# A change to a kernel

A Trainium2 kernel in raw Bass. Each change is traced through the code before it is run; then its result is given, and at the end why.

## The inputs

From the reference program:

~~~python
kernel_name = 'mk_flamingo_gated_d2_seqx_r4_7173f2'
~~~

The reference program's inputs, by name, type and shape:

~~~text
x: float32 [16, 128, 256]
ctx_1024: float32 [16, 128, 256]
mask_Bx1xS2_bk0: bool [16, 1, 128]
g_xattn: float32 [2]
g_ffn: float32 [2]
L0_ffn_Wg: float32 [256, 8]
L0_ffn_W_in: float32 [8, 256, 1024]
L0_ffn_W_out: float32 [8, 512, 256]
L1_xattn_Wq: float32 [256, 256]
L1_xattn_bq: float32 [256]
L1_xattn_Wk: float32 [256, 256]
L1_xattn_bk: float32 [256]
L1_xattn_Wv: float32 [256, 256]
L1_xattn_bv: float32 [256]
L1_ffn_gate_w: float32 [8, 256]
L1_ffn_w1: float32 [8, 256, 1024]
L1_ffn_w2: float32 [8, 1024, 256]
~~~

## The kernel

This version passes the check below. Parts that the changes do not touch are left out, as marked.

~~~python
import math
from contextlib import ExitStack
import numpy as np
import concourse.bass as bass
from concourse import mybir
ALU = mybir.AluOpType
ACT = mybir.ActivationFunctionType
AX = mybir.AxisListType
F32 = mybir.dt.float32
F32R = mybir.dt.float32r
BF16 = mybir.dt.bfloat16
F16 = mybir.dt.float16
# ... lines 13 to 15 left out
P = 128
NB, S, D = 16, 128, 256
T = NB * S
DC = D // P
E, K = 8, 2
QB = 4
NQ = NB // QB
QN = QB * P
NG = K * NB
F0 = 512
F1 = 1024
CAP = math.ceil(K * T / E * 1.25)
CT = CAP // P
# ... lines 29 to 33 left out
NA = max(TILES0, 2 * PAIRS1)
SLOTS1 = 4
GROUPS = 4
HALF = CAP // 2
FB0 = F0 // P
FB1 = F1 // P
PIECES = 4
# ... lines 41 to 44 left out
WIN = DC * 2 * F0
WOUT0 = F0 // P * D
WOUT1 = F1 // P * D
SCALE = 1.0 / math.sqrt(D)
# ... lines 49 to 57 left out
MAP_PARTS = 4
MAP_BLOCKS = 2
# ... lines 60 to 79 left out
def build(nc, x, ctxt, mask, g_xattn, g_ffn, wg0, w_in, w_out, wq, bq, wk, bk, wvT, wv, bvc, bv, wg1T, w1, w2, cf_d, out):
    with ExitStack() as ctx:
        def sb(name, shape, dt=F32):
            return ctx.enter_context(nc.sbuf_tensor(name, shape, dt))
        def sem(name):
            return ctx.enter_context(nc.semaphore(name))
        xn_rows = [nc.dram_tensor(f"xn_rows{layer}", [T, width], F32) for layer, width in ((0, D), (1, DG))]
        y_rows = nc.dram_tensor("y_rows", [K * T + NA * P, D], F32)
# ... lines 88 to 91 left out
        xs = sb("xs", [P, NB, D])
        cx = sb("cx", [P, NB, D])
        cT_all = sb("cT_all", [P, DC, T])
        vv = sb("vv", [P, NB, D])
        xn = sb("xn", [P, 2, QB, D])
        xT = sb("xT", [P, DC, QN])
        h1 = flat(cT_all[:, :, :])[:, 0:GROUPS * 512]
# ... lines 99 to 102 left out
        xhi, xlo = (sb(n, [P, DC, CAP], F32R) for n in ("xhi", "xlo"))
        hhi, hlo = (sb(n, [P, FB0 * CAP], F32R) for n in ("hhi", "hlo"))
        mask_at = flat(cx[:, 0:QB, :]).bitcast(BF16)
        qT = flat(cx[:, 2 * QB:3 * QB, :]).rearrange("p (c n) -> p c n", c=DC)
# ... lines 107 to 113 stand in the diff
        bqbk = sb("bqbk", [P, DC])
        q_bias = sb("q_bias", [P, DC])
# ... lines 116 to 122 stand in the diff
        tg = sb("tg", [P, 4])
        tg2 = sb("tg2", [P, 1])
        sums = sb("sums", [P, 2, QB])
        stats = sb("stats", [P, QB, 6])
        mv = sb("mv", [P, 1 + 3 * NQ, QB, 2])
        sd = sb("sd", [P, 1 + 3 * NQ, QB])
        lnv = sb("lnv", [P, 1 + 3 * NQ, QB])
        rstd = sb("rstd", [P, 1 + 3 * NQ, QB])
        nmr = sb("nmr", [P, 1 + 3 * NQ, QB])
# ... lines 132 to 152 left out
        gates = sb("gates", [P, NG])
# ... lines 154 to 163 left out
        def context_at(q):
            return cT_all[:, :, q * QN:(q + 1) * QN]
# ... lines 166 to 173 left out
        PA, PB, PC, PD = psum("PA"), psum("PB"), psum("PC"), psum("PD")
# ... lines 175 to 177 left out
        wvg_psum = PA[:, 0, 0:(DC + 1) * E]
        def c(name):
            return cf[:, CF[name][0]:CF[name][1]]
        ident, decay = c("ident"), c("decay")
        before, ones_b = (cb[:, a:b] for a, b in (CB["before"], CB["ones"]))
# ... lines 183 to 188 left out
        def pair_at(x, pair):
            at = tiles_of(pair)
# ... lines 191 to 194 left out
        def place(n, q):
            return 1 + (n - 1) * NQ + q if n else 0
        def xn3(q):
            return 1 - q % 2
        def yk(q, k):
            return ((ys[:, 0:QB, :], ys[:, QB:2 * QB, :]),
                    (xg[:, 2 * CT - QB:2 * CT, :], ring[:, 0:QB * D].rearrange("p (b d) -> p b d", b=QB)))[q % 2][k]
        cf_in, cb_ready, g_in, small_in, mask_in = (sem(n) for n in (
            "cf_in", "cb_ready", "g_in", "small_in", "mask_in"))
        x_in = [sem(f"x_in{q}") for q in range(NQ)]
        ctx_in = [sem(f"ctx_in{q}") for q in range(NQ)]
        zero_ready, zero_out = sem("zero_ready"), sem("zero_out")
        sq_ready, ret_done, ret_used = sem("sq_ready"), sem("ret_done"), sem("ret_used")
        evac_ready, evac_done = sem("evac_ready"), sem("evac_done")
        v_ready = sem("v_ready")
        a_done, row_read = sem("a_done"), sem("row_read")
        wv_in, wg_ready, x1_ready, vg_done, vg_ready = (sem(n) for n in (
            "wv_in", "wg_ready", "x1_ready", "vg_done", "vg_ready"))
        var_ready, sd_ready = sem("var_ready"), sem("sd_ready")
        mean_ready, square_ready = sem("mean_ready"), sem("square_ready")
        ln_ready, root2_ready = sem("ln_ready"), sem("root2_ready")
        coef_ready, xn0_ready, wide_ready, pad_ready = (sem(n) for n in (
            "coef_ready", "xn0_ready", "wide_ready", "pad_ready"))
        xn_ready, lg_done, lg_used, tanh_ready = (sem(n) for n in (
            "xn_ready", "lg_done", "lg_used", "tanh_ready"))
# ... lines 220 to 227 left out
        win_in, wout_in = [[sem(f"{n}{layer}") for layer in (0, 1)] for n in ("win_in", "wout_in")]
        win_hi, win_lo, wout_hi, wout_lo = [[sem(f"{n}{layer}") for layer in (0, 1)] for n in (
            "win_hi", "win_lo", "wout_hi", "wout_lo")]
        g0_in = [sem(f"g0_in{s}") for s in range(2 * CT)]
        s0_out = [sem(f"s0_out{s}") for s in range(2 * CT)]
        xt0_done, xt0_hi, xt0_lo, hid0_done, gelu_done, hid0_used, h0_hi, h0_lo = (sem(n) for n in (
# ... lines 234 to 239 stand in the diff
        sc_done, sc_ready, exp_done, pv_done, pv_used = (sem(n) for n in (
            "sc_done", "sc_ready", "exp_done", "pv_done", "pv_used"))
        first_ready, chosen_ready, apart_ready = sem("first_ready"), sem("chosen_ready"), sem("apart_ready")
        tab_ready, base_out, gate_out = sem("tab_ready"), sem("base_out"), sem("gate_out")
# ... lines 244 to 252 left out
        EV1 = {at: k + 1 for k, at in enumerate((
            ("cT", 0), ("v", 0), ("xT", 0), ("s", 0), ("w", 0), ("xT", 1), ("xT", 2), ("xT", 3), ("wv", 0),
            ("cT", 1), ("v", 1), ("cT", 2), ("cT", 3), ("v", 2), ("v", 3)))}
# ... lines 256 to 262 stand in the diff
            return context_at(NQ - 1) if q % 2 else xT[:, :, :]
# ... lines 264 to 270 stand in the diff
                if 0 <= q < NQ:
                    EV2[n, q] = len(EV2) + 1
        VAR, COEF, XN = {}, {}, {}
        for t in range(NQ + 2):
            for order, norms in ((VAR, ((0, t), (1, t - 1))), (COEF, ((1, t - 2), (0, t))), (XN, ((1, t - 2),))):
# ... lines 276 to 283 left out
        def tiles(dram, row0, n):
            return dram[row0:row0 + n * P, :].rearrange("(b p) d -> p b d", p=P)
# ... lines 286 to 292 left out
        def piece_in(w, n):
# ... lines 294 to 308 left out
        def _(sp):
            for q in range(NQ):
                sp.dma_start(xs[:, q * QB:(q + 1) * QB, :],
                             x[q * QB:(q + 1) * QB].rearrange("b p d -> p b d")).then_inc(x_in[q], 16)
                if q == 0:
                    sp.dma_start(cf[:, :], cf_d).then_inc(cf_in, 16)
                sp.dma_start(cx[:, q * QB:(q + 1) * QB, :],
                             ctxt[q * QB:(q + 1) * QB].rearrange("b p d -> p b d")).then_inc(ctx_in[q], 16)
                if q == 0:
# ... lines 318 to 324 stand in the diff
                    for n, w in enumerate((wg0, wg1T)):
                        sp.dma_start(wg[:, n, :, 0:E], w.rearrange("(c p) e -> p c e", p=P)).then_inc(small_in, 16)
            sp.dma_start(wv_rows, wv.rearrange("(c p) d -> p c d", p=P)).then_inc(wv_in, 16)
            sp.dma_start(mask8[:, :], mask.rearrange("b o s -> (b o s)").partition_broadcast(P)).then_inc(mask_in, 16)
            def load(layer, wanted, first):
                src, n = ((w_in_v, w_out_v), (w1_v, w2_v))[layer][1 - first], (DC, (FB0, FB1)[layer])[1 - first]
                dst = raw[:, 0:WIN] if first else raw[:, WIN:WIN + (WOUT0, WOUT1)[layer]]
                sp.dma_start(dst.rearrange("p (c f) -> p c f", c=n), src[wanted])\
                    .then_inc((win_in if first else wout_in)[layer], 16)
            load(0, 0, False)
            sp.wait_ge(zero_ready, 1)
            for n in range(K * NQ):
                sp.dma_start(tiles(y_rows, n * QN, QB), ys[:, 0:QB, :]).then_inc(zero_out, 16)
            for q in range(NQ):
                if q == NQ - 1:
                    sp.wait_ge(ret_done, NQ)
                    load(0, 0, True)
                sp.wait_ge(xn_ready, XN[1, q])
                sp.dma_start(tiles(xn_rows[0], q * QN, QB), xn[:, q % 2]).then_inc(xn_out0[q % 2], 16)
            sp.wait_ge(xt0_done, PAIRS)
            for e in range(1, E):
                for hi, lo, first in ((win_hi[0], win_lo[0], True), (wout_hi[0], wout_lo[0], False)):
                    sp.wait_ge(hi, 2 * e)
                    sp.wait_ge(lo, 2 * e)
                    load(0, e, first)
# ... lines 350 to 362 stand in the diff
            for q in range(NQ):
                sp.wait_ge(pv_used, q + 1)
                sp.dma_start(tiles(out, q * QN, QB), xs[:, q * QB:(q + 1) * QB, :]).then_inc(base_out, 16)
                if q == NQ - 1:
                    sp.wait_ge(gate_rows_ready, 1)
                    sp.dma_start(tiles(xn_rows[1], 0, NB)[:, :, D:DG], gate_rows[:, :, :]).then_inc(gate_out, 16)
                sp.wait_ge(xn_ready, XN[3, q])
                sp.dma_start(tiles(xn_rows[1], q * QN, QB)[:, :, 0:D], xn[:, xn3(q)]).then_inc(xn_out1[xn3(q)], 16)
            sp.wait_ge(tab_ready, 1)
            with sp.Fori(0, PAIRS1) as j:
                changes = sp.value_load(tabi[0:1, TAB_LANDED, bass.ds(j, 1)], min_val=0, max_val=16 * (E + 1))
                with sp.If(changes > 0):
# ... lines 375 to 377 left out
                    for hi, lo, first in ((win_hi[1], win_lo[1], True), (wout_hi[1], wout_lo[1], False)):
                        sp.wait_ge(hi, need)
                        sp.wait_ge(lo, need)
                        load(1, e, first)
        @block.gpsimd
        def _(pool):
            pool.memset(ys[:, 0:QB, :], 0.0).then_inc(zero_ready, 1)
            for t in range(NQ):
# ... lines 386 to 390 left out
                if t == 0:
                    pool.wait_ge(cf_in, 16)
                    pool.wait_ge(small_in, 16 * 9)
                    pool.tensor_tensor(bqbk[:, :], bqk[:, 0, :], bqk[:, 1, :], ALU.mult).then_inc(wide_ready, 1)
                    for k in range(DC):
                        pool.tensor_tensor(bv_wide[:, k, :], c("ones"), bqk[:, 2, k:k + 1].broadcast_to([P, P]),
                                           ALU.mult).then_inc(wide_ready, 1)
            def value_bias(n):
                pool.wait_ge(evac_done, EV1["v", n // QB])
                ins = pool.tensor_tensor(vv[:, n, :], vv[:, n, :], bvb[:, :], ALU.add)
                if n % QB == QB - 1:
                    ins.then_inc(v_ready, 1)
            def gather0(e, behind=None):
                for t in range(CT):
                    s = (e % 2) * CT + t
                    if behind is not None:
                        pool.wait_ge(hid0_done, behind * STEPS0 + t + 2)
                    pool.indirect_dma_start(xg[:, s, :], None, xn_rows[0].ap(), bass.IndirectOffsetOnAxis(
                        ap=row_x[:, e % E * CT + t:e % E * CT + t + 1], axis=0)).then_inc(g0_in[s], 16)
                    if behind in (0, 1) and t < QB:
                        value_bias(behind * QB + t)
            def scatter0(e):
                for t in range(CT):
                    s = (e % 2) * CT + t
                    pool.wait_ge(y0_evac, 2 + e * CT + t + 1)
                    pool.indirect_dma_start(y_rows.ap(), bass.IndirectOffsetOnAxis(
                        ap=row_y[:, e * CT + t:e * CT + t + 1], axis=0), ys[:, s, :], None).then_inc(s0_out[s], 16)
                    if e >= 1:
                        pool.wait_ge(s0_out[s - CT if s >= CT else s + CT], 16 * ((e + 1) // 2))
                        pool.sem_inc(ys0_free, 1)
# ... lines 421 to 423 left out
            pool.wait_ge(zero_out, 16 * K * NQ)
# ... lines 425 to 432 left out
            def share(q):
                pool.wait_ge(y_in[q], 32)
                n = q * QB + QB - 1
                rows = [yk(q, k)[:, QB - 1, :] for k in range(K)]
                for k in range(K):
                    ins = pool.tensor_tensor(rows[k], rows[k], gates[:, k * NB + n:k * NB + n + 1]
                                             .broadcast_to([P, D]), ALU.mult)
                for k in range(K):
                    ins.then_inc(pool_chain, 1)
                    pool.wait_ge(pool_chain, (q - 1) * K + k + 1)
# ... lines 443 to 449 stand in the diff
            early, last = slice(0, NB - QB), slice(NB - QB, NB)
            pool.wait_ge(chosen_ready, 1)
            pool.tensor_tensor(rr[:, 0, early], top[:, early, 1], top[:, early, 0], ALU.subtract)\
                .then_inc(pool_chain, 1)
            pool.wait_ge(pool_chain, gate_step)
            for q in (NQ - 2, NQ - 1):
                m = place(3, q)
                pool.wait_ge(sd_ready, VAR[3, q])
                pool.tensor_tensor(nmr[:, m, :], mv[:, m, :, 0], rstd[:, m, :], ALU.mult).then_inc(coef_ready, 1)
# ... lines 459 to 475 left out
            def gate1(p):
                for j in (2 * p, 2 * p + 1):
                    at_row = xg1[j % SLOTS1]
                    pool.wait_ge(g1_in[j % SLOTS1], 16 * (j // SLOTS1 + 1))
                    at = slot_gate[:, j:j + 1]
# ... lines 481 to 519 left out
        def _(act):
# ... lines 521 to 524 left out
            def root(n, q, scale=1.0):
                if (n, q) not in ((3, NQ - 2), (3, NQ - 1)):
                    act.wait_ge(var_ready, VAR[n, q])
                m = place(n, q)
                act.activation(lnv[:, m, :], mv[:, m, :, 1], ACT.Ln, bias=c("eps"), scale=scale).then_inc(ln_ready, 1)
                act.wait_ge(ln_ready, VAR[n, q])
                act.activation(rstd[:, m, :], lnv[:, m, :], ACT.Exp, scale=-0.5).then_inc(sd_ready, 1)
                if n == 2:
                    act.activation(sd[:, m, :], lnv[:, m, :], ACT.Exp, scale=0.5).then_inc(root2_ready, 1)
            def normalise(n, q, dst):
                act.wait_ge(coef_ready, COEF[n, q])
                for b in range(QB):
                    ins = act.activation(dst[:, b, :], xs[:, q * QB + b, :], ACT.Identity,
                                         scale=rstd[:, place(n, q), b:b + 1], bias=nmr[:, place(n, q), b:b + 1])
                ins.then_inc(xn_ready if n else xn0_ready, 1)
            def context_out(q):
                act.wait_ge(evac_ready, EV1["cT", q])
                act.activation(context_at(q), turned_at(q)[:, :, :], ACT.Copy).then_inc(evac_done, 1)
            def sums_out():
                act.wait_ge(evac_ready, EV1["s", 0])
                act.activation(flat(wg_mean[:, :, :]), wg_sum, ACT.Copy, scale=-1.0 / D).then_inc(evac_done, 1)
            def weights_out():
                act.wait_ge(evac_ready, EV1["w", 0])
                for k in range(DC):
                    act.activation(wqkT[:, k, :], PD[:, 1 - k, 0:D], ACT.Copy)
                    act.activation(q_bias[:, k:k + 1], q_bias_psum[k], ACT.Copy)
                    act.activation(wg[:, 1, k, E:E + 1], key_bias_psum[k], ACT.Copy, scale=SCALE)
                act.activation(row_term[:, :], row_term_psum, ACT.Copy, scale=SCALE).then_inc(evac_done, 1)
            def values_out(q):
                act.wait_ge(evac_ready, EV1["v", q])
                act.activation(flat(vv[:, q * QB:(q + 1) * QB, :]), flat(values_at(q)[:, :, :]), ACT.Copy)\
                    .then_inc(evac_done, 1)
            def rows_out(q):
                act.wait_ge(evac_ready, EV1["xT", q])
# ... lines 559 to 565 stand in the diff
                normalise(1, q, xn[:, q % 2])
            root(0, 0)
            normalise(0, 0, xn0[0])
            context_out(0)
            root(0, 1)
            normalise(0, 1, xn0[1])
            values_out(0)
            root(1, 0)
# ... lines 574 to 616 left out
            def evac0(par, e, tiles_now):
                for t in tiles_now:
                    act.wait_ge(y0_done, e * CT + t + 1)
                    act.wait_ge(ys0_free, e * CT + t + 1)
                    act.activation(ys[:, par * CT + t, :], PD[:, (par * CT + t) % 2, 0:D], ACT.Copy)\
                        .then_inc(y0_evac, 1)
# ... lines 623 to 634 left out
            act.activation(rr[:, 1, :], rr[:, 0, :], ACT.Exp).then_inc(e_ready, 1)
            act.activation(warm[:, 0:1], c("eps"), ACT.Gelu)
            values_out(1)
            act.sem_inc(y0_evac, 2)
# ... lines 639 to 642 left out
            out0(0, 0)
            with act.Fori(0, E // 2 - 1) as i:
                for par in (1, 0):
                    e = i * 2 + 2 - par
# ... lines 647 to 661 stand in the diff
            def queries_out(q):
                act.wait_ge(evac2_ready, EV2["qT", q])
                for k in range(DC):
                    ins = act.activation(qT[:, k, :], PB[:, k, :], ACT.Identity, bias=q_bias[:, k:k + 1])
                ins.then_inc(evac2_done, 1)
            def exponents(q):
                act.wait_ge(sc_ready, q + 1)
                for b in range(QB):
                    ins = act.activation(prb[:, b, :], scores_at(q)[:, b * S:(b + 1) * S], ACT.Exp,
                                         bias=att[:, q % 2, 1, b:b + 1], scale=SCALE,
                                         accum_out=att[:, q % 2, 2, b:b + 1])
                ins.then_inc(exp_done, 1)
            def shares_turned(q):
                act.wait_ge(evac2_ready, EV2["pT", q])
                act.activation(pT[:, :, :], PA[:, 1, :].rearrange("p (b s) -> p b s", b=QB), ACT.Copy)\
                    .then_inc(evac2_done, 1)
            def last_norm(q):
# ... lines 679 to 686 stand in the diff
                    exponents(t - 1)
                root(2, t + 1)
                queries_out(t)
                normalise(2, t + 1, xn[:, 0])
                if t >= 1:
                    shares_turned(t - 1)
            root(3, 0)
# ... lines 694 to 702 left out
            def row_sums(q):
# ... lines 704 to 706 left out
                act.activation(mv[:, m, :, 0], sums[:, n - 1, :], ACT.Copy, scale=-1.0 / D).then_inc(mean_ready, 1)
                act.wait_ge(mean_ready, n)
                for b in range(QB):
                    ins = act.activation(junk[:, b, :], xs[:, q * QB + b, :], ACT.Square,
                                         bias=mv[:, m, b, 0:1], accum_out=mv[:, m, b, 1:2])
                ins.then_inc(square_ready, 1)
# ... lines 713 to 722 left out
            for b in range(QB):
                ins = act.activation(rr[:, 1, early + b:early + b + 1], rr[:, 0, early + b:early + b + 1], ACT.Exp,
                                     scale=rstd[:, place(3, NQ - 1), b:b + 1])
# ... lines 726 to 737 left out
            def landed(p):
# ... lines 739 to 805 left out
        def _(dve):
            links = [0]
            def link(ins):
                links[0] += 1
                ins.then_inc(chain, 1)
                dve.wait_ge(chain, links[0])
# ... lines 812 to 819 left out
            def coefs(n, q):
                dve.wait_ge(sd_ready, VAR[n, q])
                m = place(n, q)
                link(dve.scalar_tensor_tensor(nmr[:, m, :], mv[:, m, :, 0], -1.0, rstd[:, m, :], ALU.mult, ALU.mult))
                dve.sem_inc(coef_ready, 1)
# ... lines 825 to 879 left out
            link(dve.tensor_copy(cb[:, :], cf[:, CF["before"][0]:CF["ones"][1]]))
# ... lines 881 to 901 left out
            def pick(base=None):
                at = flat(loc[:, :, :])
# ... lines 904 to 913 left out
            def turned_slots(layer):
# ... lines 915 to 917 left out
                dve.sem_inc(rows_ready, 1)
            slot, real = (PD[:, 0, 128 + n * NA:128 + (n + 1) * NA] for n in range(MAP_BLOCKS))
            def maps(layer, high_slot):
# ... lines 921 to 926 left out
                for n in range(MAP_PARTS):
                    at = slice(n * NG // MAP_PARTS, (n + 1) * NG // MAP_PARTS)
                    dve.tensor_tensor(ohb[:, at, :], smi[:, 1, at].unsqueeze(2).broadcast_to([P, NG // MAP_PARTS, P]),
                                      c("iota").unsqueeze(1).broadcast_to([P, NG // MAP_PARTS, P]), ALU.is_equal)\
                        .then_inc(map_ready, 1)
# ... lines 932 to 938 stand in the diff
            pick()
            link(dve.tensor_scalar(sm[:, 1, :], smi[:, 0, :], float(CAP), float(64), ALU.is_ge, ALU.mult))
            link(dve.scalar_tensor_tensor(sm[:, 2, :], eidx[:, :], float(CT), smi[:, 2, :], ALU.mult, ALU.add))
            link(dve.tensor_tensor(sm[:, 3, :], sm[:, 1, :], sm[:, 2, :], ALU.add))
            dve.wait_ge(zero_out, 16 * K * NQ)
            maps(0, sm[:, 3, :])
            link(dve.tensor_tensor(lg[:, :, :], lg[:, :, :], top[:, :, 0:1].broadcast_to([P, NB, E]), ALU.subtract))
            of_token = root_of(1)
            link(dve.tensor_tensor(lg[:, :, :], lg[:, :, :], of_token.unsqueeze(2).broadcast_to([P, NB, E]), ALU.mult))
            link(dve.tensor_tensor(rr[:, 0, :], top[:, :, 1], top[:, :, 0], ALU.subtract))
            link(dve.tensor_tensor(rr[:, 0, :], rr[:, 0, :], of_token, ALU.mult))
            dve.sem_inc(e_arg, 1)
# ... lines 951 to 957 left out
            dve.sem_inc(target0_ready, 1)
            def gates0():
# ... lines 960 to 964 left out
                for k, p in enumerate((rr[:, 3, :], rr[:, 1, :])):
                    ins = dve.tensor_tensor(sm[:, 5, k * NB:(k + 1) * NB], p, sm[:, 4, k * NB:(k + 1) * NB], ALU.mult)
# ... lines 967 to 971 left out
                for k in range(K):
                    ins = dve.tensor_tensor(gates[:, k * NB:(k + 1) * NB], sm[:, 5, k * NB:(k + 1) * NB],
# ... lines 974 to 984 left out
            def win0(e, k):
                dve.wait_ge(win_hi[0], e * DC + k + 1)
                at = slice(k * 2 * F0, (k + 1) * 2 * F0)
# ... lines 988 to 1036 left out
            def split1(before_it, hi_done, done, piece, now=range(PIECES)):
                for n in now:
                    dve.wait_ge(hi_done, before_it + n + 1)
                    low(piece(wlo, n), piece(raw, n), piece(whi, n)).then_inc(done, 1)
            def combine(q):
                dve.wait_ge(y_in[q], 32)
                for k in range(K):
                    for b in range(QB - 1 if q else QB):
                        n = q * QB + b
                        ins = dve.scalar_tensor_tensor(xs[:, n, :], yk(q, k)[:, b, :],
                                                       gates[:, k * NB + n:k * NB + n + 1], xs[:, n, :],
                                                       ALU.mult, ALU.add)
                    link(ins)
                if q:
# ... lines 1051 to 1062 stand in the diff
                quad = slice(q * QB, (q + 1) * QB)
                link(dve.tensor_tensor(lg[:, quad, :], logits[:, quad, 0:E],
                                       sd[:, place(2, q), :].unsqueeze(2).broadcast_to([P, QB, E]), ALU.mult))
                link(dve.tensor_tensor(part_lg[:, :, :], mixed[:, quad, :],
                                       att[:, q % 2, 3, :].unsqueeze(2).broadcast_to([P, QB, E]), ALU.mult))
                dve.sem_inc(lg_used, 1)
                link(dve.tensor_tensor(lg[:, quad, :], lg[:, quad, :], part_lg[:, :, :], ALU.add))
            def attended(q):
                dve.wait_ge(pv_done, q + 1)
                for b in range(QB):
                    xb = xs[:, q * QB + b, :]
                    n = q - NQ + 2
                    ins = dve.scalar_tensor_tensor(xb, PC[:, b // 2, (b % 2) * D:(b % 2 + 1) * D],
# ... lines 1076 to 1078 left out
                dve.sem_inc(pv_used, 1)
            def row_terms(q):
# ... lines 1081 to 1083 left out
                dve.sem_inc(row_read, 1)
            def highest(q):
# ... lines 1086 to 1090 left out
                dve.sem_inc(sc_ready, 1)
# ... lines 1092 to 1094 left out
                link(dve.tensor_scalar(att[:, q % 2, 3, :], att[:, q % 2, 3, :], tg[:, 1:2], None, ALU.mult))
            def chosen(q):
                best_two(lg, range(q * QB, (q + 1) * QB))
            def joined(q):
# ... lines 1099 to 1115 stand in the diff
                highest(t)
                if t >= 1:
                    shares(t - 1)
                    mixed_logits(t - 1)
                if t >= 2:
                    chosen(t - 2)
            coefs(3, 0)
# ... lines 1123 to 1132 left out
            dve.sem_inc(chosen_ready, 1)
# ... lines 1134 to 1254 left out
        def _(pe):
            def turn(src, dst=PB):
                for k in range(DC):
                    for b in range(QB):
                        mm = pe.transpose(dst[:, k, b * P:(b + 1) * P], src[:, b, k * P:(k + 1) * P], ident)
                return mm
            def product(dst, lhs, rhs):
                for k, (a, b) in enumerate(zip(lhs, rhs)):
                    mm = pe.matmul(dst, a, b, start=(k == 0), stop=(k == len(lhs) - 1))
                return mm
# ... lines 1265 to 1283 left out
            def retention(q):
# ... lines 1285 to 1289 left out
                for n in range(2):
                    mm = pe.matmul(retained_at(q)[:, n, :], decay, flat(cx2[:, q % 2, 2 * n:2 * n + 2, :]), start=True, stop=True)
# ... lines 1292 to 1294 left out
            def weights(k):
                w_q, w_k = wqkv[:, 0], wqkv[:, 1]
                at = slice(k * P, (k + 1) * P)
# ... lines 1298 to 1304 left out
                mm = product(PD[:, 1 - k, 0:D], [w_q[:, m, at] for m in range(DC)], [w_k[:, m, :] for m in range(DC)])
                if k == DC - 1:
                    mm.then_inc(evac_ready, 1)
            def value_weights():
# ... lines 1309 to 1315 left out
                product(wvg_psum[:, DC * E:(DC + 1) * E], [bv_wide[:, m, :] for m in range(DC)],
                        [wg[:, 1, m, 0:E] for m in range(DC)]).then_inc(evac_ready, 1)
            def context(q):
                pe.wait_ge(ctx_in[q], 16)
                if q >= 1:
                    pe.wait_ge(evac_done, EV1["xT", NQ - 1] if q == 1 else EV1["v", 1])
                turn(cx[:, q * QB:(q + 1) * QB, :], turned_at(q)).then_inc(evac_ready, 1)
            def rows(q):
                pe.wait_ge(x1_ready, q + 1)
                pe.wait_ge(evac_done, EV1["xT", q - 1] if q else EV1["cT", 0])
                turn(xs[:, q * QB:(q + 1) * QB, :]).then_inc(evac_ready, 1)
            def values(q):
                pe.wait_ge(evac_done, EV1["cT", q])
                if q == 0:
                    pe.wait_ge(small_in, 16 * 9)
                cT = context_at(q)
# ... lines 1332 to 1338 stand in the diff
                if q >= 2:
                    pe.wait_ge(ret_used, NQ)
# ... lines 1341 to 1352 stand in the diff
            context(0)
            busy(4)
            values(0)
# ... lines 1356 to 1380 left out
            def invert(layer):
                pe.wait_ge(slot_ready, layer + 1)
                for g in range(NG):
                    if g % (NG // MAP_PARTS) == 0:
                        pe.wait_ge(map_ready, layer * MAP_PARTS + g // (NG // MAP_PARTS) + 1)
                    mm = pe.matmul(PD[:, 0, 128:128 + MAP_BLOCKS * NA], ohb[:, g, :], rhs_a[:, g, :], start=(g == 0),
# ... lines 1387 to 1397 left out
            def exact(dst, lhs_hi, lhs_lo, rhs_hi, rhs_lo, first=True, last=True):
                n = len(lhs_hi)
                for k in range(n):
                    for a, b in ((lhs_hi, rhs_hi), (lhs_hi, rhs_lo), (lhs_lo, rhs_hi)):
                        mm = pe.matmul(dst, a[k], b[k], start=(first and k == 0 and a is lhs_hi and b is rhs_hi),
# ... lines 1403 to 1415 left out
            def hid0(i, par, e, width, steps_now):
                for s in steps_now:
# ... lines 1418 to 1422 left out
                    for n in range(2):
                        col = n * F0 + fb * P
                        for k in range(DC):
                            if s == 0 and n == 0:
                                pe.wait_ge(win_lo[0], e * DC + k + 1)
                            mm = exact((PA, PC)[s % 2][:, n, 0:width],
# ... lines 1429 to 1432 left out
            def out0(par, e, width, tiles_now):
                for t in tiles_now:
# ... lines 1435 to 1439 left out
                    if t * P < 2 * width:
                        at = t * P + (HALF - width) * (t * P // width)
# ... lines 1442 to 1446 left out
            def expert0(i, par, e):
# ... lines 1448 to 1463 left out
                output(range(1, CT))
# ... lines 1465 to 1467 left out
            with pe.Fori(0, E // 2) as i:
                for par in range(2):
                    expert0(i, par, i * 2 + par)
# ... lines 1471 to 1489 stand in the diff
                    mm = product(PB[:, m, :], [wqkT[:, k, m * P:(m + 1) * P] for k in range(DC)],
                                 [xT[:, k, :] for k in range(DC)])
                mm.then_inc(evac2_ready, 1)
            def shares_turned(q):
                pe.wait_ge(exp_done, q + 1)
                if q >= 1:
                    pe.wait_ge(evac2_done, EV2["pT", q - 1])
                for b in range(QB):
                    mm = pe.transpose(PA[:, 1, b * S:(b + 1) * S], prb[:, b, :], ident)
# ... lines 1499 to 1506 stand in the diff
                pe.matmul(scores_at(t), ident16[:, :], mask_at[:, t * QN:(t + 1) * QN], start=True, stop=False)
                pe.wait_ge(evac2_done, EV2["qT", t])
                for b in range(QB):
                    for k in range(DC):
                        mm = pe.matmul(scores_at(t)[:, b * S:(b + 1) * S], qT[:, k, b * P:(b + 1) * P],
                                       cT[:, k, b * P:(b + 1) * P], start=False,
                                       stop=(b == QB - 1 and k == DC - 1))
                mm.then_inc(sc_done, 1)
            def mixed(q):
# ... lines 1516 to 1518 left out
                for b in range(QB):
                    n = NB * (E + 1) + (q * QB + b) * E
                    mm = pe.matmul(PD[:, 0, n:n + E], pT[:, b, :], vg[:, q * QB + b, :], start=True, stop=True)
                mm.then_inc(lg_done, 1)
            def attended(q):
                if q >= 1:
                    pe.wait_ge(pv_used, q)
                else:
                    pe.wait_ge(v_ready, NQ)
                for b in range(QB):
                    mm = pe.matmul(PC[:, b // 2, (b % 2) * D:(b % 2 + 1) * D], pT[:, b, :], vv[:, q * QB + b, :],
                                   start=True, stop=True)
                mm.then_inc(pv_done, 1)
            for t in range(NQ):
                rows_turned(t)
# ... lines 1534 to 1552 left out
            def xt1(i, par, p, filler=0):
                pe.wait_ge(xt1_lo, p + 1)
                for t in range(2):
# ... lines 1556 to 1559 left out
                    for k in range(DC):
                        mm = pe.transpose(PB[:, par, k * WIDE1 + t * P:k * WIDE1 + (t + 1) * P],
                                          xg1[s][:, k * P:(k + 1) * P], ident)
                mm.then_inc(xt1_done, 1)
            def hid1(par, p, g):
# ... lines 1565 to 1568 left out
                for n in range(2):
                    f = 2 * g + n
                    mm = exact(PA[:, g % 2, n * WIDE1:(n + 1) * WIDE1],
# ... lines 1572 to 1574 left out
            def out1(par, p, g):
# ... lines 1576 to 1579 left out
                for t in range(2):
                    for n in range(2):
                        a = g * 512 + n * WIDE1 + t * P
                        at = slice(WIN + (2 * g + n) * D, WIN + (2 * g + n + 1) * D)
# ... lines 1584 to 1615 left out
def flat(ap):
    return ap.rearrange("p a b -> p (a b)")
# ... lines 1618 to 1645 left out
~~~

## The check

Each version is built for the chip and then run in the instruction-level simulator with its race detector on. The run must end, and the outputs must be finite and agree with the reference within bounds. A version can fail by a data race, a semaphore race, a deadlock, NaN or inf, wrong values, a read of memory that it has not written, or a refusal by the build. The simulator fills memory that was never written with NaN and refuses most reads of bytes that still belong to an earlier tile. The race detector takes semaphore waits and drains, with what follows from them, as order. Queue order serves between TensorE's matmuls and transposes, except in the row-tile case below; on another engine it does not order a compute instruction's write after an earlier compute instruction's read, whatever the distance. It also counts as data races, when nothing orders them, two engines on one PSUM bank and 32-partition quadrant, reads included; two matmuls from different row tiles of one tiling mode into one bank and quadrant; and two Pool instructions in which different Q7 cores both read or both write the same 16 partitions, the cores being counted from each operand's start partition. A wait on an engine's compute instruction covers its earlier compute instructions. Most reads of SBUF or PSUM bytes last written under another tensor's name are refused, padding included.

## Change 1, to the kernel above

~~~diff
--- before.py
+++ after.py
@@ -107,7 +107,8 @@
         xg = sb("xg", [P, 2 * CT, D])
         ys = sb("ys", [P, 2 * CT, D])
         mask8 = sb("mask8", [P, NB * S], U8)
-        wqkv = sb("wqkv", [P, 3, DC, D])
+        wqkv = sb("wqkv", [P, 2, DC, D])
+        wvx = sb("wvx", [P, DC, D + E])
         bqk = sb("bqk", [P, 3, DC])
         bvb = sb("bvb", [P, D])
         wg = sb("wg", [P, 2, DC, E + 1])
@@ -116,7 +117,7 @@
         row_term = sb("row_term", [P, 1])
         ident16 = sb("ident16", [P, P], BF16)
         wg_mean = sb("wg_mean", [P, 2, E])
-        wvg = sb("wvg", [P, DC + 1, E])
+        vg_bias = sb("vg_bias", [P, E])
         vg = sb("vg", [P, NB, E])
         part_lg = sb("part_lg", [P, QB, E])
         gts = sb("gts", [P, 4])
@@ -234,6 +235,8 @@
             "xt0_done", "xt0_hi", "xt0_lo", "hid0_done", "gelu_done", "hid0_used", "h0_hi", "h0_lo"))
         y0_done, y0_evac, ys0_free = sem("y0_done"), sem("y0_evac"), sem("ys0_free")
         y_in = [sem(f"y_in{q}") for q in range(NQ)]
+        y_first, var_first, ln_first, sd_first, coef_first, xn_first, xn_last = (sem(n) for n in (
+            "y_first", "var_first", "ln_first", "sd_first", "coef_first", "xn_first", "xn_last"))
         yk_used, gates_ready, share_done, pool_chain = (sem(n) for n in (
             "yk_used", "gates_ready", "share_done", "pool_chain"))
         evac2_ready, evac2_done = sem("evac2_ready"), sem("evac2_done")
@@ -256,7 +259,9 @@
         def retained_at(q):
             return PC if q == NQ - 1 else PA
         def values_at(q):
-            return PB if q == 2 else PC
+            return PC
+        def value_banks(q):
+            return (PA, PB) if q % 2 else (PC, PD)
         def turned_at(q):
             return PA if q == NQ - 1 else PB
         def rows_at(q):
@@ -264,7 +269,7 @@
         def logits_at(q):
             return (PD, PC)[q // 2][:, q % 2, 0:QB * E]
         def vg_at(q):
-            return (PA, PD)[q // 2][:, q % 2, 0:QB * E]
+            return PA[:, q % 2, 0:QB * E]
         EV2 = {}
         for t in range(NQ + 1):
             for n, q in (("xT2", t), ("qT", t), ("pT", t - 1)):
@@ -318,7 +323,8 @@
                     sp.dma_start(gts[:, 0:2], g_xattn.partition_broadcast(P)).then_inc(g_in, 16)
                     sp.dma_start(gts[:, 2:4], g_ffn.partition_broadcast(P)).then_inc(g_in, 16)
                     for n, w in enumerate((wq, wk, wvT)):
-                        sp.dma_start(wqkv[:, n, :, :], w.rearrange("(c p) d -> p c d", p=P)).then_inc(small_in, 16)
+                        sp.dma_start(wqkv[:, n, :, :] if n < 2 else wvx[:, :, 0:D],
+                         w.rearrange("(c p) d -> p c d", p=P)).then_inc(small_in, 16)
                     for n, b in enumerate((bq, bk, bvc)):
                         sp.dma_start(bqk[:, n, :], b).then_inc(small_in, 16)
                     sp.dma_start(bvb[:, :], bv.partition_broadcast(P)).then_inc(small_in, 16)
@@ -350,13 +356,18 @@
             def fetch(q):
                 for k in range(K):
                     sp.dma_start(yk(q, k), tiles(y_rows, k * T + q * QN, QB)).then_inc(y_in[q], 16)
+            def fetch_half(landed, b):
+                for k in range(K):
+                    sp.dma_start(yk(0, k)[:, b:b + 2, :], tiles(y_rows, k * T + b * P, 2)).then_inc(landed, 16)
             for hi, lo, first in ((win_hi[0], win_lo[0], True), (wout_hi[0], wout_lo[0], False)):
                 sp.wait_ge(hi, 2 * E)
                 sp.wait_ge(lo, 2 * E)
                 load(1, 0, first)
             for s in range(2 * CT):
                 sp.wait_ge(s0_out[s], 16 * E // 2)
-            for q in range(NQ):
+            fetch_half(y_first, 0)
+            fetch_half(y_in[0], 2)
+            for q in range(1, NQ):
                 if q >= 2:
                     sp.wait_ge(yk_used, q - 1)
                 fetch(q)
@@ -443,7 +454,10 @@
                     ins = pool.tensor_tensor(xs[:, n, :], xs[:, n, :], rows[k], ALU.add)
                 ins.then_inc(share_done, 1)
             pool.wait_ge(gates_ready, 1)
-            for q in range(1, NQ):
+            share(1)
+            for n in range(3 * QB, 4 * QB):
+                value_bias(n)
+            for q in range(2, NQ):
                 share(q)
             pool.drain()
             gate_step = (NQ - 1) * K + 1
@@ -559,7 +573,8 @@
                 act.activation(rows_at(q), PB[:, :, :], ACT.Copy).then_inc(evac_done, 1)
             def value_weights_out():
                 act.wait_ge(evac_ready, EV1["wv", 0])
-                act.activation(flat(wvg[:, :, :]), wvg_psum, ACT.Copy).then_inc(evac_done, 1)
+                act.activation(wvx[:, :, D:D + E], wvg_psum[:, 0:DC * E].rearrange("p (c e) -> p c e", e=E), ACT.Copy)
+                act.activation(vg_bias[:, :], wvg_psum[:, DC * E:(DC + 1) * E], ACT.Copy).then_inc(evac_done, 1)
             def normalise1(q):
                 if q >= 2:
                     act.wait_ge(xn_out0[q % 2], 16 * (q // 2))
@@ -647,15 +662,17 @@
                     hid0(e)
                     out0(par, e)
             hid0(E - 1)
-            evac0(1, E - 1, range(CT))
-            context_out(2)
-            context_out(3)
-            act.preload_act_table_set("natural_log_exp_and_others")
             def split1(arrived, count, done, piece, now=range(PIECES)):
                 act.wait_ge(arrived, count)
                 for n in now:
                     act.activation(piece(whi, n), piece(raw, n), ACT.Copy).then_inc(done, 1)
-            split1(win_in[1], 16, win_hi[1], piece_in)
+            for t in range(CT):
+                evac0(1, E - 1, [t])
+                if t < PIECES:
+                    split1(win_in[1], 16, win_hi[1], piece_in, (t,))
+            context_out(2)
+            context_out(3)
+            act.preload_act_table_set("natural_log_exp_and_others")
             def rows_turned(q):
                 act.wait_ge(evac2_ready, EV2["xT2", q])
                 act.activation(xT[:, :, :], PB[:, :, :], ACT.Copy).then_inc(evac2_done, 1)
@@ -679,8 +696,32 @@
                 if q >= 2:
                     act.wait_ge(xn_out1[xn3(q)], 16)
                 normalise(3, q, xn[:, xn3(q)])
-            root(2, 0)
-            normalise(2, 0, xn[:, 0])
+            def wide_values_out(q):
+                act.wait_ge(evac_ready, EV1["v", q])
+                for n in range(2):
+                    ins = act.activation(vv[:, q * QB + 2 * n:q * QB + 2 * n + 2, :], value_banks(q)[n][:, :, 0:D], ACT.Copy)
+                ins.then_inc(evac_done, 1)
+            wide_values_out(3)
+            def root_half(at, var, counted, ln, sd_done):
+                m = place(2, 0)
+                act.wait_ge(var, counted)
+                act.activation(lnv[:, m, at], mv[:, m, at, 1], ACT.Ln, bias=c("eps")).then_inc(ln, 1)
+                act.wait_ge(ln, VAR[2, 0] if ln is ln_ready else 1)
+                act.activation(rstd[:, m, at], lnv[:, m, at], ACT.Exp, scale=-0.5).then_inc(sd_done, 1)
+                ins = act.activation(sd[:, m, at], lnv[:, m, at], ACT.Exp, scale=0.5)
+                if sd_done is sd_ready:
+                    ins.then_inc(root2_ready, 1)
+            def normalise_half(tiles_now, coef, counted, done):
+                m = place(2, 0)
+                act.wait_ge(coef, counted)
+                for b in tiles_now:
+                    ins = act.activation(xn[:, 0, b, :], xs[:, b, :], ACT.Identity, scale=rstd[:, m, b:b + 1],
+                                         bias=nmr[:, m, b:b + 1])
+                ins.then_inc(done, 1)
+            root_half(slice(0, 2), var_first, 1, ln_first, sd_first)
+            normalise_half((0, 1), coef_first, 1, xn_first)
+            root_half(slice(2, QB), var_ready, VAR[2, 0], ln_ready, sd_ready)
+            normalise_half((2,), coef_ready, COEF[2, 0], xn_ready)
             for t in range(NQ - 1):
                 rows_turned(t)
                 if t >= 1:
@@ -932,7 +973,16 @@
             def value_gates(q):
                 dve.wait_ge(vg_done, q + 1)
                 link(dve.tensor_tensor(vg[:, q * QB:(q + 1) * QB, :], vg_at(q).rearrange("p (b e) -> p b e", e=E),
-                                       wvg[:, DC:DC + 1, :].broadcast_to([P, QB, E]), ALU.add))
+                                       vg_bias[:, :].unsqueeze(1).broadcast_to([P, QB, E]), ALU.add))
+                dve.sem_inc(vg_ready, 1)
+            def wide_gates(q):
+                dve.wait_ge(evac_ready, EV1["v", q])
+                if q == NQ - 1:
+                    dve.wait_ge(evac_done, EV1["v", q])
+                for n in range(2):
+                    ins = dve.tensor_tensor(vg[:, q * QB + 2 * n:q * QB + 2 * n + 2, :], value_banks(q)[n][:, :, D:D + E],
+                                            vg_bias[:, :].unsqueeze(1).broadcast_to([P, 2, E]), ALU.add)
+                link(ins)
                 dve.sem_inc(vg_ready, 1)
             one_hots(0)
             dve.wait_ge(rank_done, 1)
@@ -1051,12 +1101,12 @@
                     dve.wait_ge(share_done, q)
             masks()
             split1(0, win_hi[1], win_lo[1], piece_in)
-            value_gates(2)
+            wide_gates(2)
             def values_joined(q):
-                dve.wait_ge(evac_ready, EV1["v", q])
-                dve.tensor_tensor(vv[:, q * QB:(q + 1) * QB, :],
-                                  flat(values_at(q)[:, :, :]).rearrange("p (b d) -> p b d", b=QB),
-                                  bvb[:, :].unsqueeze(1).broadcast_to([P, QB, D]), ALU.add).then_inc(v_ready, 1)
+                for n in range(2):
+                    ins = dve.tensor_tensor(vv[:, q * QB + 2 * n:q * QB + 2 * n + 2, :], value_banks(q)[n][:, :, 0:D],
+                                            bvb[:, :].unsqueeze(1).broadcast_to([P, 2, D]), ALU.add)
+                ins.then_inc(v_ready, 1)
             def mixed_logits(q):
                 dve.wait_ge(lg_done, NQ + q + 1)
                 dve.wait_ge(root2_ready, q + 1)
@@ -1099,17 +1149,45 @@
                 combine(q)
                 dve.sem_inc(yk_used, 1)
                 norm_stats(2, q)
-            joined(0)
-            value_gates(3)
             values_joined(2)
-            coefs(2, 0)
+            def combine_half(b0, k):
+                for b in (b0, b0 + 1):
+                    ins = dve.scalar_tensor_tensor(xs[:, b, :], yk(0, k)[:, b, :], gates[:, k * NB + b:k * NB + b + 1],
+                                                   xs[:, b, :], ALU.mult, ALU.add)
+                link(ins)
+            def stats_half(b0, done):
+                for b in (b0, b0 + 1):
+                    ins = dve.bn_stats(stats[:, b, :], xs[:, b, :])
+                link(ins)
+                for b in (b0, b0 + 1):
+                    ins = dve.bn_aggr(mv[:, place(2, 0), b, :], stats[:, b, :])
+                ins.then_inc(done, 1)
+            def coefs_half(at, sd_done, counted, done):
+                m = place(2, 0)
+                dve.wait_ge(sd_done, counted)
+                link(dve.scalar_tensor_tensor(nmr[:, m, at], mv[:, m, at, 0], -1.0, rstd[:, m, at], ALU.mult, ALU.mult))
+                dve.sem_inc(done, 1)
+            dve.wait_ge(y_first, 32)
+            combine_half(0, 0)
+            combine_half(0, 1)
+            stats_half(0, var_first)
+            wide_gates(3)
+            dve.wait_ge(y_in[0], 32)
+            combine_half(2, 0)
+            dve.wait_ge(var_first, 1)
+            coefs_half(slice(0, 2), sd_first, 1, coef_first)
+            combine_half(2, 1)
+            dve.sem_inc(yk_used, 1)
+            stats_half(2, var_ready)
+            dve.wait_ge(var_ready, VAR[2, 0])
+            coefs_half(slice(2, QB), sd_ready, VAR[2, 0], coef_ready)
+            dve.tensor_scalar(xn[:, 0, QB - 1, :], xs[:, QB - 1, :], rstd[:, place(2, 0), QB - 1:QB],
+                              nmr[:, place(2, 0), QB - 1:QB], ALU.mult, ALU.add).then_inc(xn_last, 1)
             for t in range(NQ - 1):
                 joined(t + 1)
                 if t >= 2:
                     attended(t - 2)
                 coefs(2, t + 1)
-                if t == 0:
-                    values_joined(3)
                 row_terms(t)
                 if t >= 2:
                     norm_stats(3, t - 2)
@@ -1332,7 +1410,14 @@
                 for b in range(QB):
                     mm = product(values_at(q)[:, b // 2, (b % 2) * D:(b % 2 + 1) * D],
                                  [cT[:, k, b * P:(b + 1) * P] for k in range(DC)],
-                                 [wqkv[:, 2, k, :] for k in range(DC)])
+                                 [wvx[:, k, 0:D] for k in range(DC)])
+                mm.then_inc(evac_ready, 1)
+            def wide_values(q):
+                pe.wait_ge(evac_done, EV1["cT", q])
+                cT = context_at(q)
+                for b in range(QB):
+                    mm = product(value_banks(q)[b // 2][:, b % 2, 0:D + E],
+                                 [cT[:, k, b * P:(b + 1) * P] for k in range(DC)], [wvx[:, k, :] for k in range(DC)])
                 mm.then_inc(evac_ready, 1)
             def rows_router(q):
                 pe.wait_ge(evac_done, max(EV1["xT", q], EV1["w", 0]))
@@ -1341,12 +1426,10 @@
                 router(0, q)
             def value_gates(q, tiles_now=range(QB)):
                 pe.wait_ge(evac_done, max(EV1["cT", q], EV1["wv", 0]))
-                if q >= 2:
-                    pe.wait_ge(y0_evac, 2 + E * CT)
                 cT = context_at(q)
                 for b in tiles_now:
                     mm = product(vg_at(q)[:, b * E:(b + 1) * E], [cT[:, k, b * P:(b + 1) * P] for k in range(DC)],
-                                 [wvg[:, k, :] for k in range(DC)])
+                                 [wvx[:, k, D:D + E] for k in range(DC)])
                 if QB - 1 in tiles_now:
                     mm.then_inc(vg_done, 1)
             retention(0)
@@ -1471,19 +1554,30 @@
             pe.wait_ge(hid0_used, E * STEPS0 + 2)
             context(2)
             context(3)
-            value_gates(2)
-            value_gates(3)
-            values(2)
-            values(3)
-            for n in range(16):
-                pe.matmul(PA[:, 0, 0:P], ident, decay, start=True, stop=True)
+            pe.wait_ge(y0_evac, 2 + E * CT)
+            wide_values(2)
+            wide_values(3)
+            pe.wait_ge(v_ready, 3)
+            pe.wait_ge(vg_ready, 3)
+            for n in range(32):
+                pe.matmul(PC[:, 0, 0:P], ident, decay, start=True, stop=True)
             def rows_turned(t):
-                pe.wait_ge(xn_ready, XN[2, t])
                 if t == 0:
-                    pe.wait_ge(v_ready, NQ - 1)
+                    pe.wait_ge(evac_done, EV1["v", 3])
+                    pe.wait_ge(vg_ready, NQ)
+                    pe.wait_ge(xn_first, 1)
+                    for b in range(QB):
+                        if b == 2:
+                            pe.wait_ge(xn_ready, XN[2, 0])
+                        if b == 3:
+                            pe.wait_ge(xn_last, 1)
+                        for k in range(DC):
+                            mm = pe.transpose(PB[:, k, b * P:(b + 1) * P], xn[:, 0, b, k * P:(k + 1) * P], ident)
+                    mm.then_inc(evac2_ready, 1)
                 else:
+                    pe.wait_ge(xn_ready, XN[2, t])
                     pe.wait_ge(evac2_done, EV2["qT", t - 1])
-                turn(xn[:, 0]).then_inc(evac2_ready, 1)
+                    turn(xn[:, 0]).then_inc(evac2_ready, 1)
             def queries(t):
                 pe.wait_ge(evac2_done, EV2["xT2", t])
                 for m in range(DC):
@@ -1499,8 +1593,6 @@
                 mm.then_inc(evac2_ready, 1)
             def scores(t):
                 pe.wait_ge(pad_ready, 2)
-                if t == 1:
-                    pe.wait_ge(vg_ready, NQ)
                 if t >= 2:
                     pe.wait_ge(exp_done, t - 1)
                 cT = context_at(t)
~~~

### Trace

1. The hunks, in order.
 - `wqkv` shrinks to two blocks; new `wvx [P, DC, D+E]`. `wvg` becomes `vg_bias [P, E]`.
 - Seven new semaphores: `y_first`, `var_first`, `ln_first`, `sd_first`, `coef_first`, `xn_first`, `xn_last`.
 - `values_at` is always PC; `value_banks(q)` gives (PC, PD) or (PA, PB); `vg_at` is always PA.
 - SP: wvT goes to `wvx[:, :, 0:D]`; quad 0 of `y_rows` is fetched in two halves, on `y_first` and `y_in[0]`.
 - Pool: `value_bias` for n = 12..15 after `share(1)`.
 - ACT: `value_weights_out` writes `wvx` and `vg_bias`; last `evac0` interleaved with `split1`; new `wide_values_out(3)`; halves of norm (2, 0).
 - DVE: `wide_gates`, `values_joined` over banks, halves of combine, stats and coefs, last tile of `xn`.
 - PE: `wide_values(2)`, `wide_values(3)`, new waits on `v_ready`, `vg_ready`, `evac_done`, `xn_first`, `xn_last`; the wait on `vg_ready` in `scores` goes.

2. Is every column of `wvx` written before use? Columns 0..255 come from the SP transfer, covered by `small_in` 16*9: three weights, three biases, bvb, two gate weights make nine, unchanged. Columns 256..263 come from ACT before `evac_done` 9, and `value_gates` waits for `max(EV1["cT", q], EV1["wv", 0])`. `wide_values` waits for `EV1["cT", q]`, 12 or 13, which is later than 9. Closed. Space: `wqkv` loses 512 floats and `wvx` adds 528; `wvg` loses 24 and `vg_bias` adds 8. The net is zero.

3. Does a wide matmul fit a bank? D+E = 264 fp32 is 1056 bytes, at `[:, b % 2, 0:264]`, so each tile has its own 2 KiB bank and its own start and stop group. It fits.

4. Which banks are still busy at `wide_values(2)`? It writes PC and PD. PE waits `y0_evac` at `2 + E * CT`, which covers the expert outputs read from PD, and `hid0_used` at its final count, which covers the hidden banks. `wide_values(3)` writes PA and PB after `evac_done` 13, when ACT has read `turned_at(2)` = PB and `turned_at(3)` = PA. These hold.

5. Order for quad 2: `wide_gates(2)` and `values_joined(2)` are both DVE reads of PC and PD after `evac_ready` 14. PE then waits `v_ready` 3 and `vg_ready` 3 before filling PC with 32 matmuls. Could the third `v_ready` come from Pool's quad 3 instead of DVE's quad 2? Pool's `value_bias(12)` begins with `pool.wait_ge(evac_done, EV1["v", n // QB])`, so the answer depends on how `evac_done` gets there.

6. Counting EV1: cT0 1, v0 2, xT0 3, s 4, w 5, xT1 6, xT2 7, xT3 8, wv 9, cT1 10, v1 11, cT2 12, cT3 13, v2 14, v3 15. `evac_ready` is incremented once per entry by PE: after the change, `wide_values(2)` gives 14 and `wide_values(3)` gives 15. This side is complete.

7. Counting `evac_done`: the printed incrementers are `context_out` (4 quads), `values_out` (quads 0 and 1), `rows_out` (4), `sums_out`, `weights_out` and `value_weights_out` (the last with one increment on its second activation). That is 4+2+4+3 = 13. After `context_out(3)` the count is 13, which matches cT3.

8. Who makes 14 for v2? In the old code quads 2 and 3 were evacuated by DVE's `values_joined`, which increments `v_ready` only. In the new code `values_joined(2)` still ends `.then_inc(v_ready, 1)`, and `wide_gates(2)` ends with `link(ins)`, which increments `chain`, and `sem_inc(vg_ready, 1)`. Neither touches `evac_done`. ACT has only `wide_values_out(3)`, a single `ins.then_inc(evac_done, 1)` after its two-trip loop. So `evac_done` goes 13 → 14 and stops.

9. Could an unseen line add the missing one? From ACT's `context_out(3)` to `wide_values_out(3)` every line is printed, with no such increment. An earlier surplus on ACT would make the waits at 12 and 13 of the passing code meet early. Other engines have left-out lines, but no printed line there increments `evac_done`, and no printed old wait asks for 14 or 15.

10. Who waits for 15? DVE in `wide_gates(3)`: `if q == NQ - 1: dve.wait_ge(evac_done, EV1["v", q])`. Pool in `value_bias(12)`. PE in `rows_turned(0)`: `pe.wait_ge(evac_done, EV1["v", 3])`. All three stand at 15 with the semaphore at 14.

11. What follows: DVE stops before `combine_half(2, 0)`, so `coef_first` is never incremented. ACT finishes `root_half` for the first half and then stands in `normalise_half((0, 1), coef_first, 1, xn_first)`. SP's `fetch(2)` waits `yk_used` 1, which DVE would give later. Nobody remains to bring the fifteenth count.

12. This answers step 5: Pool's quad 3 cannot increment `v_ready` first, as Pool never passes its wait, so the third count is DVE's.

13. Other places before the stop: the first half is `yk(0, k)[:, 0:2, :]` with 2 transfers × 16 = 32 on `y_first`; the other half is 32 on `y_in[0]`. Both match their waits. Interleaved `split1` with `(t,)` waits `win_in[1]` 16, which SP loads after `win_hi[0]` and `win_lo[0]` reach `2 * E`, splits that need no tile of the last expert's output to be evacuated. `ln_first` 1 is reached by the Ln just before. DVE incrementing `var_first` and waiting on it is satisfied by its own `bn_aggr`. No earlier fault is seen.

14. Forecast: the stop at `evac_done` 14 against waits for 15 holds on every schedule, being a missing count rather than a matter of timing. No race is found ahead of it. The run is expected to hang with DVE, Pool and PE on that semaphore.

Verdict before the run: it deadlocks (chance of passing: 4 in 100).

### Result

The version deadlocked.

~~~text
DeadlockException: Deadlock detected!
simulate(): machine quiescent with 31 timeline(s) still parked — deadlock:
  core 0 I-160: parked on SemWait { wait: SyncWait { sync_type: semaphore, id: 212, ant_name: Some("yk_used"), wait_mode: sem_ge_imm, wait_value: Some(1), wait_reg: None }, receive_overhead_ns: 0 }
  core 0 I-1968: parked on SemWait { wait: SyncWait { sync_type: semaphore, id: 209, ant_name: Some("coef_first"), wait_mode: sem_ge_imm, wait_value: Some(1), wait_reg: None }, receive_overhead_ns: 8 }
  core 0 I-3392: parked on SemWait { wait: SyncWait { sync_type: semaphore, id: 119, ant_name: Some("evac_done"), wait_mode: sem_ge_imm, wait_value: Some(15), wait_reg: None }, receive_overhead_ns: 7 }
[cut]
~~~

## Trying a fix

Steps 7 to 10 found it: `evac_done` stops at 14, and I-3392 is parked on 15. I-160 (`yk_used` 1) and I-1968 (`coef_first` 1) follow, as step 11 says; the message is cut. Step 12's order lapses once 15 arrives, so Pool also needs a wait on `v_ready`.

~~~diff
--- before.py
+++ after.py
@@ -456,4 +456,5 @@
             pool.wait_ge(gates_ready, 1)
             share(1)
+            pool.wait_ge(v_ready, NQ - 1)
             for n in range(3 * QB, 4 * QB):
                 value_bias(n)
@@ -700,6 +701,6 @@
                 act.wait_ge(evac_ready, EV1["v", q])
                 for n in range(2):
-                    ins = act.activation(vv[:, q * QB + 2 * n:q * QB + 2 * n + 2, :], value_banks(q)[n][:, :, 0:D], ACT.Copy)
-                ins.then_inc(evac_done, 1)
+                    act.activation(vv[:, q * QB + 2 * n:q * QB + 2 * n + 2, :], value_banks(q)[n][:, :, 0:D], ACT.Copy)\
+                        .then_inc(evac_done, 1)
             wide_values_out(3)
             def root_half(at, var, counted, ln, sd_done):
~~~

ACT's two copies now bring 14 and 15, both after its own 13, so PE's wait for 13 stays sound; an increment from DVE could have overtaken it. Pool's fourth `v_ready` now follows DVE's third, so PE's wait for 3 counts the right ones. DVE reaches `values_joined(2)` without needing Pool's quad 3, so no cycle appears. The risk is a fault in the half-quad code, which the hang kept from running. Chance of passing: 80 in 100.

The patched version passed the check.

The run confirms that the build with both edits passes; it was not run on a chip. The patch cures the hang. The `v_ready` wait was not tested alone, and it gives up the overlap of Pool's quad 3 bias with DVE's `values_joined(2)`.

The forecast's "which the hang kept from running" is too wide: DVE ran `stats_half(0, var_first)` before it parked, and ACT the first `root_half`.

## Why change 1 failed

The rule comes from the code: a wait for at least a count is met only if enough increments reach it, and a position in `EV1` adds none. Before the change the printed waits on `evac_done` went no higher than 13; DVE took quads 2 and 3 on `evac_ready`.

A chip would hang too (not run): the Trainium skill's page "Debugging Trainium Hangs" lists unsatisfiable semaphore waits as a cause.

The trace in hindsight. The trace's forecast was right, and by the real cause. Step 8 decided it, on step 7's count of 13. Steps 10 and 11 hold and agree with the parked waits.

Steps 7 and 9 rest partly on left-out lines, since the calls of several evacuations are not printed; the parked wait for 15, and the pass once ACT gave one increment more, bear them out.

Steps 5 and 12 saw that two engines could supply the third `v_ready` and closed it only because Pool never passes its wait. That holds for the failing version alone. In the patched version Pool passes, and its own wait for `NQ - 1` puts its last increment after DVE's.

To carry over. When evacuations move between engines while waits use positions in one numbered list, count the increments of the done semaphore separately from those of the ready semaphore. Where a stuck wait hides a second producer of a shared count, check that count again as if the wait were met.
